# A change to a kernel

A Trainium2 kernel in Tile for eight cores. Each change is traced through the code before it is run; then its result is given, and at the end why.

## The inputs

From the reference program:

~~~python
kernel_name = 'mk_decoder_postln_d1_seqx_r8_aa621c'
~~~

The reference program's inputs, by name, type and shape, before any split over the cores:

~~~text
x: bfloat16 [64, 64, 256]
ctx_1024: bfloat16 [64, 64, 128]
fside_BxSx2_0: bfloat16 [64, 64, 2]
L0_attn_Wq: bfloat16 [256, 256]
L0_attn_bq: bfloat16 [256]
L0_attn_Wk: bfloat16 [256, 256]
L0_attn_bk: bfloat16 [256]
L0_attn_Wv: bfloat16 [256, 256]
L0_attn_bv: bfloat16 [256]
L0_attn_Wo: bfloat16 [256, 256]
L0_attn_bo: bfloat16 [256]
L0_xattn_Wq: bfloat16 [256, 256]
L0_xattn_Wkv: bfloat16 [128, 512]
L0_xattn_Wout: bfloat16 [256, 256]
L0_xattn_bout: bfloat16 [256]
L0_ffn_w_gate: bfloat16 [1024, 256]
L0_ffn_w_up: bfloat16 [1024, 256]
L0_ffn_w_down: bfloat16 [256, 1024]
~~~

## The kernel

This version passes the check below.

~~~python
import math
import ml_dtypes
import numpy as np
from concourse import mybir
from concourse.kernels.custom_comms.operand import get_peer_info
from concourse.libnrt import PhysicalAddress, logical_to_physical_core_id
BF = mybir.dt.bfloat16
F32 = mybir.dt.float32
ACT = mybir.ActivationFunctionType
ALU = mybir.AluOpType
SH = ("core_a", "core_b", "hbm")
def input_shard_spec():
    return {
        "x": (SH, None, None),
        "ctx_1024": (SH, None, None),
        "fside_BxSx2_0": (SH, None, None),
    }
def _const_tables():
    p = np.arange(128)
    ident = np.eye(128, dtype=np.float32)
    start = 2 ** (-(2 ** (-(math.log2(16) - 3))))
    slopes = [start * start**i for i in range(16)]
    k = p % 64
    q = np.arange(64)
    bias = np.zeros((128, 8, 64), np.float32)
    for pair in range(8):
        for par in range(2):
            rows = slice(64 * par, 64 * par + 64)
            kk = k[rows][:, None]
            bias[rows, pair, :] = np.where(kk <= q[None, :], -4 * slopes[2 * pair + par] * (q[None, :] - kk), -1e5)
    mask = np.zeros((128, 8), np.float32)
    for par in range(2):
        mask[:, par] = (p // 16) % 2 == par
    for c in range(4):
        mask[:, 2 + c] = (p // 8) % 4 == c
    ones_s = np.zeros((128, 32), np.float32)
    ones_s[:64, :16] = 1
    ones_s[64:, 16:] = 1
    ones_x = np.zeros((128, 2, 32), np.float32)
    for ab in range(2):
        ones_x[:64, ab, 16 * ab : 16 * ab + 8] = 1
        ones_x[64:, ab, 16 * ab + 8 : 16 * ab + 16] = 1
    avg = np.full((128, 128), 1.0 / 256, np.float32)
    cm = np.zeros((128, 2, 256), np.float32)
    for ft in range(2):
        cm[:, ft, :] = -1.0 / 256
        cm[p, ft, ft * 128 + p] += 1.0
    sel = np.zeros((128, 2, 128), np.float32)
    for a in range(2):
        for h in range(2):
            for t in range(2):
                cols = np.arange(128) % 8 == a * 4 + h * 2 + t
                sel[a * 2 + h, 0, cols] = 1.0
                sel[4 + a * 2 + h, 1, cols] = -1.0 if t == 0 else 1.0
    one = np.concatenate([ident, mask, bias.reshape(128, 512)], axis=1).astype(ml_dtypes.bfloat16)
    two = np.concatenate(
        [ones_s, ones_x.reshape(128, 64), avg, cm.reshape(128, 512), sel.reshape(128, 256)], axis=1
    ).astype(ml_dtypes.bfloat16)
    small = np.zeros((128, 12), np.float32)
    small[:, 0:6] = mask[:, 0:6]
    small[:, 6] = 1e-5
    for rg in range(4):
        small[:, 8 + rg] = p // 32 == rg
    ind = np.zeros((32, 16, 128), np.float32)
    for n in range(16):
        ind[2 * n, n, :64] = 1
        ind[2 * n + 1, n, 64:] = 1
    return one, two, small, ind.reshape(32, 2048).astype(ml_dtypes.bfloat16)
def kernel(tc, ins, outs):
    nc = tc.nc
    one_np, two_np, small_np, ind_np = _const_tables()
    one_d = nc.inline_tensor(one_np, name="tbl_one")
    two_d = nc.inline_tensor(two_np, name="tbl_two")
    small_d = nc.inline_tensor(small_np, name="tbl_small")
    ind_d = nc.inline_tensor(ind_np, name="tbl_ind")
    out = outs[0]
    x2d = ins["x"].rearrange("b s e -> (b s) e")
    c2d = ins["ctx_1024"].rearrange("b s e -> (b s) e")
    f2d = ins["fside_BxSx2_0"].rearrange("b s e -> (b s) e")
    halves = range(2)
    with tc.sbuf_pool(name="sb", bufs=1) as sb, tc.sbuf_pool(name="wk", bufs=2) as wk, tc.psum_pool(
        name="ps", bufs=1
    ) as ps:
        def unit(name):
            return ps.tile([128, 2, 512], F32, name=name, tag="u", bufs=4)
        xT = sb.tile([128, 2, 512], BF, name="xT")
        wqT = sb.tile([128, 2, 256], BF, name="wqT")
        wkT = sb.tile([128, 2, 256], BF, name="wkT")
        wvT = sb.tile([128, 2, 256], BF, name="wvT")
        cT = sb.tile([128, 1, 512], BF, name="cT")
        wxoT = sb.tile([128, 2, 256], BF, name="wxoT")
        wgT = sb.tile([128, 2, 1024], BF, name="wgT")
        wuT = sb.tile([128, 2, 1024], BF, name="wuT")
        wdT = sb.tile([128, 8, 256], BF, name="wdT")
        one = sb.tile([128, 648], BF, name="one")
        two = sb.tile([128, 992], BF, name="two")
        small = sb.tile([128, 12], F32, name="small")
        pos = sb.tile([128, 4, 2], BF, name="pos")
        wo = sb.tile([128, 2, 256], BF, name="wo")
        wxq = sb.tile([128, 2, 256], BF, name="wxq")
        wkv = sb.tile([128, 1, 512], BF, name="wkv")
        bcol = sb.tile([128, 4, 2], BF, name="bcol")
        nc.scalar.dma_start(out=pos[:], in_=f2d.rearrange("(i p) a -> p i a", p=128))
        nc.scalar.dma_start(out=one[:], in_=one_d[:, :])
        nc.gpsimd.dma_start(out=bcol[:, 0, :], in_=ins["L0_attn_bq"].rearrange("(t p) -> p t", p=128))
        nc.gpsimd.dma_start(out=small[:], in_=small_d[:, :])
        nc.sync.dma_start_transpose(xT[:], x2d)
        nc.sync.dma_start_transpose(wqT[:], ins["L0_attn_Wq"][:, :])
        nc.sync.dma_start_transpose(wkT[:], ins["L0_attn_Wk"][:, :])
        nc.sync.dma_start_transpose(wvT[:], ins["L0_attn_Wv"][:, :])
        nc.sync.dma_start(out=two[:], in_=two_d[:, :])
        nc.sync.dma_start(out=wkv[:, 0, :], in_=ins["L0_xattn_Wkv"][:, :])
        nc.sync.dma_start_transpose(cT[:], c2d)
        nc.sync.dma_start(out=wo[:], in_=ins["L0_attn_Wo"].rearrange("(t p) o -> p t o", p=128))
        nc.sync.dma_start(out=wxq[:], in_=ins["L0_xattn_Wq"].rearrange("(t p) o -> p t o", p=128))
        nc.sync.dma_start_transpose(wxoT[:], ins["L0_xattn_Wout"][:, :])
        nc.sync.dma_start_transpose(wgT[:], ins["L0_ffn_w_gate"][:, :])
        nc.sync.dma_start_transpose(wuT[:], ins["L0_ffn_w_up"][:, :])
        nc.sync.dma_start_transpose(wdT[:], ins["L0_ffn_w_down"][:, :])
        for i, nm in enumerate(["L0_attn_bv", "L0_attn_bo", "L0_xattn_bout"]):
            nc.gpsimd.dma_start(out=bcol[:, 1 + i, :], in_=ins[nm].rearrange("(t p) -> p t", p=128))
        ident = one[:, 0:128]
        bmask = one[:, 128:136]
        abias = one[:, 136:648].rearrange("p (t r q) -> p t r q", t=2, r=4)
        ones_s = two[:, 0:32]
        ones_x = two[:, 32:96].rearrange("p (a c) -> p a c", a=2)
        avg = two[:, 96:224]
        cm = two[:, 224:736].rearrange("p (t o) -> p t o", t=2)
        sel = two[:, 736:992].rearrange("p (c o) -> p c o", c=2)
        eps = small[:, 6:7]
        warm = sb.tile([128, 512], BF, name="warm")
        nc.vector.memset(warm[:], 0.0)
        vbd = [sb.tile([128, 4, 8, 32], BF, name=f"vbd{h}") for h in halves]
        vx = [sb.tile([128, 4, 768], BF, name=f"vx{h}") for h in halves]
        brow = sb.tile([128, 2, 256], BF, name="brow")
        onesr = sb.tile([128, 256], BF, name="onesr")
        mhalf = sb.tile([128, 2], F32, name="mhalf")
        nc.vector.memset(vbd[0][:], 0.0)
        nc.vector.memset(vbd[1][:], 0.0)
        nc.vector.memset(brow[:], 0.0)
        nc.gpsimd.memset(onesr[:], 1.0)
        nc.gpsimd.memset(mhalf[:], -0.5)
        for h in halves:
            nc.gpsimd.memset(vx[h][:], 0.0)
        pw = unit("pw")
        for i in range(9):
            nc.tensor.matmul(pw[:, i % 2, :], warm[:, 0:128], warm[:], start=True, stop=True)
        turn = sb.tile([128, 4, 2, 2, 2], F32, name="turn")
        whole = sb.tile([128, 32], F32, name="whole")
        trg = sb.tile([128, 4, 8], BF, name="trg")
        for c, phase in ((0, 0.25), (1, 0.0)):
            for k, freq in ((0, 1.0), (1, 0.01)):
                nc.vector.tensor_scalar(
                    turn[:, :, c, :, k], pos[:], freq / (2 * math.pi), phase, op0=ALU.mult, op1=ALU.add
                )
        turnf = turn[:].rearrange("p i c a k -> p (i c a k)")
        MAGIC = 12582912.0
        nc.vector.tensor_scalar(whole[:], turnf, MAGIC, -MAGIC, op0=ALU.add, op1=ALU.add)
        nc.vector.tensor_tensor(turnf, turnf, whole[:], op=ALU.subtract)
        nc.scalar.activation(trg[:].rearrange("p i c -> p (i c)"), turnf, ACT.Sin, scale=6.283185)
        tc.keep_in_program_order(nc.scalar.preload_act_table_set("natural_log_exp_and_others"))
        qT = [sb.tile([128, 2, 256], BF, name=f"qT{h}") for h in halves]
        kbd = [sb.tile([128, 2, 4, 2, 64], BF, name=f"kbd{h}") for h in halves]
        kxbd = [sb.tile([128, 2, 4, 4, 64], BF, name=f"kxbd{h}") for h in halves]
        qr = [sb.tile([128, 2, 256], BF, name=f"qr{h}") for h in halves]
        x1T = [sb.tile([128, 2, 256], BF, name=f"x1T{h}") for h in halves]
        x2T = [sb.tile([128, 2, 256], BF, name=f"x2T{h}") for h in halves]
        cs = sb.tile([128, 2, 512], BF, name="cs")
        woc = sb.tile([128, 2, 256], BF, name="woc")
        wxoc = sb.tile([128, 2, 256], BF, name="wxoc")
        mine = sb.tile([128, 4, 256], BF, name="mine")
        acc = sb.tile([128, 2, 8], F32, name="acc")
        okm = sb.tile([128, 16], BF, name="okm")
        flag = sb.tile([1, 1], mybir.dt.int32, name="flag")
        gt = [sb.tile([128, 8, 256], BF, name=f"gt{h}") for h in halves]
        trT = sb.tile([8, 512], BF, name="trT")
        wk2 = sb.tile([128, 1, 256], BF, name="wk2")
        wxq2 = sb.tile([128, 2, 256], BF, name="wxq2")
        def swap_pairs(w2, w):
            a = w2.rearrange("p t (f c) -> p t f c", c=2)
            b = w.rearrange("p t (f c) -> p t f c", c=2)
            nc.gpsimd.tensor_copy(a[:, :, :, 0], b[:, :, :, 1])
            nc.gpsimd.tensor_copy(a[:, :, :, 1], b[:, :, :, 0])
        swap_pairs(wk2[:], wkv[:, :, 0:256])
        swap_pairs(wxq2[:], wxq[:])
        ops = {}
        R = {}
        neg = {}
        LIMIT = 2.0**50
        def op(eng, name, *deps):
            def add(fn):
                ops[name] = (eng, deps, fn)
                return fn
            return add
        def mm(out, lhsT, rhs, first, last):
            nc.tensor.matmul(out, lhsT, rhs, start=first, stop=last, skip_group_check=True)
        def two_col(ap):
            return ap.rearrange("p (t s) -> p t s", t=2)
        @op("P", "tr")
        def _():
            pt = R["tr"] = unit("ptr")
            for i in range(4):
                mm(pt[0:8, 0, 128 * i : 128 * i + 128], trg[:, i, :], ident, True, True)
        @op("A", "trT", "tr")
        def _():
            nc.scalar.activation(trT[:], R["tr"][0:8, 0, :], ACT.Copy)
        @op("P", "pc", "trT")
        def _():
            pc = R["pc"] = unit("pc")
            for c in range(2):
                mm(pc[:, c, :], sel[0:8, c, :], trT[:], True, True)
        @op("A", "cs", "pc")
        def _():
            nc.scalar.activation(cs[:], R["pc"][:], ACT.Copy)
        def centred(name, w, wc):
            @op("P", name)
            def _():
                pw = R[name] = unit("pw" + name)
                for it in range(2):
                    for ot in range(2):
                        mm(pw[:, 0, 256 * it : 256 * it + 256], w[:, ot, 128 * it : 128 * it + 128], cm[:, ot, :], ot == 0, ot == 1)
            @op("V", name + "c", name)
            def _():
                nc.vector.tensor_copy(wc[:].rearrange("p t o -> p (t o)"), R[name][:, 0, :])
        centred("wo", wo, woc)
        centred("wx", wxoT, wxoc)
        @op("P", "br", "woc")
        def _():
            pb = R["br"] = unit("pbr")
            for kt in range(2):
                mm(pb[0:1, 0, 0:256], bcol[:, 1, kt : kt + 1], woc[:, kt, :], kt == 0, False)
            for kt in range(2):
                mm(pb[0:1, 0, 0:256], bcol[:, 2, kt : kt + 1], cm[:, kt, :], False, kt == 1)
            for kt in range(2):
                mm(pb[0:1, 0, 256:512], bcol[:, 3, kt : kt + 1], cm[:, kt, :], kt == 0, kt == 1)
        @op("V", "brc", "br")
        def _():
            nc.vector.tensor_copy(brow[0:1, :, :].rearrange("p t o -> p (t o)"), R["br"][0:1, 0, :])
        @op("V", "cmp", *[H + n for H in "AB" for n in ("e0", "e1", "r", "x0e", "x1e", "x2e", "x3e", "R")])
        def _():
            nc.vector.tensor_scalar(okm[:], acc[:].rearrange("p h k -> p (h k)"), LIMIT, None, op0=ALU.is_le)
        @op("P", "fl", "cmp")
        def _():
            fl = R["fl"] = unit("fl")
            mm(fl[0:1, 0, 0:16], onesr[:, 0:1], okm[:], True, True)
        @op("V", "flc", "fl")
        def _():
            nc.vector.tensor_reduce(flag[:], R["fl"][0:1, 0, 0:16], axis=mybir.AxisListType.X, op=ALU.min)
        def row_max(h, cross):
            nh = 32 if cross else 16
            src = qr[h] if cross else qT[h]
            qm = wk.tile([128, 4, 2, 256], BF, name="qm", bufs=1)
            for rg in range(4):
                nc.vector.tensor_scalar(qm[:, rg, :, :], src[:], small[:, 8 + rg : 9 + rg], None, op0=ALU.mult)
            mx = wk.tile([64, 4, nh], F32, name="mx", bufs=1, tag=f"mx{nh}")
            for b in range(4):
                cols = slice(64 * b, 64 * b + 64)
                if cross:
                    for ft in range(2):
                        u = unit("um")
                        for rg in range(4):
                            mm(
                                u[0:64, rg // 2, 256 * (rg % 2) : 256 * (rg % 2) + 256],
                                qm[:, rg, ft, cols],
                                kxbd[h][:, ft, b, :, :],
                                True,
                                True,
                            )
                        nc.vector.tensor_reduce(
                            mx[:, b, 16 * ft : 16 * ft + 16],
                            u[0:64, :, :].rearrange("p t (e k) -> p (t e) k", k=64),
                            axis=mybir.AxisListType.X,
                            op=ALU.max,
                        )
                else:
                    u = unit("um")
                    for ft in range(2):
                        for rg in range(4):
                            o = u[0:64, ft, 128 * rg : 128 * rg + 128]
                            mm(o, abias[:, ft, rg, :], ident, True, False)
                            mm(o, qm[:, rg, ft, cols], kbd[h][:, ft, b, :, :], False, True)
                    nc.vector.tensor_reduce(
                        mx[:, b, :],
                        u[0:64, :, :].rearrange("p t (e k) -> p (t e) k", k=64),
                        axis=mybir.AxisListType.X,
                        op=ALU.max,
                    )
            hi = wk.tile([64, 4, nh], BF, name="hi", bufs=1, tag=f"hi{nh}")
            lo = wk.tile([64, 4, nh], BF, name="lo", bufs=1, tag=f"lo{nh}")
            nc.vector.tensor_scalar(hi[:], mx[:], -1.0, None, op0=ALU.mult)
            nc.vector.scalar_tensor_tensor(lo[:], mx[:], -1.0, hi[:], op0=ALU.mult, op1=ALU.subtract)
            shifts = []
            for nm, t in (("hiT", hi), ("loT", lo)):
                u = unit("ut")
                for b in range(4):
                    mm(u[0:nh, 0, 64 * b : 64 * b + 64], t[:, b, :], ident[0:64, 0:64], True, True)
                tt = wk.tile([nh, 256], BF, name=nm, bufs=1, tag=f"{nm}{nh}")
                nc.vector.tensor_copy(tt[:], u[0:nh, 0, 0:256])
                shifts.append(tt)
            neg[h, int(cross)] = shifts
        def exact_softmax():
            ind = R["ind"] = sb.tile([32, 16, 128], BF, name="ind")
            nc.scalar.dma_start(out=ind[:].rearrange("p n c -> p (n c)"), in_=ind_d[:, :])
            for H in "AB":
                h = "AB".index(H)
                row_max(h, False)
                for n in "s0 e0 s1 e1 o ln r at wp w sq av lv n1 Q Qr".split():
                    ops[H + n][2]()
                row_max(h, True)
                for n in "x0 x0e x1 x1e x2 x2e x3 x3e O0 O1 LN R AT WP W SQ AV LV n2".split():
                    ops[H + n][2]()
                R[H].pop("y", None)
                for n in "g0 m0 u0 g1 m1 u1 g2 m2 u2 g3 m3 u3 d0 d1 st0 st1 y0 y1".split():
                    ops[H + n][2]()
        ENG = {"P": mybir.EngineType.PE, "A": mybir.EngineType.Activation, "V": mybir.EngineType.DVE}
        for e in ENG:
            op(e, "if" + e, "flc", "wxc")(None)
        def half_ops(h):
            H = "AB"[h]
            tok = slice(256 * h, 256 * h + 256)
            def hop(eng, name, *deps):
                return op(eng, H + name, *[d[1:] if d[0] == "*" else H + d for d in deps])
            r = R[H] = {}
            for nm, w in (("q", wqT), ("k", wkT)):
                @hop("P", nm)
                def _(nm=nm, w=w):
                    pp = r[nm] = unit("p" + nm)
                    for ft in range(2):
                        for kt in range(2):
                            mm(pp[:, ft, 0:256], w[:, kt, 128 * ft : 128 * ft + 128], xT[:, kt, tok], kt == 0, kt == 1)
            @hop("V", "qe", "q")
            def _():
                for ft in range(2):
                    nc.vector.tensor_scalar(qT[h][:, ft, :], r["q"][:, ft, 0:256], bcol[:, 0, ft : ft + 1], None, op0=ALU.add)
            @hop("A", "kc", "k")
            def _():
                kc = r["kc"] = wk.tile([128, 2, 256], BF, name="kc")
                nc.scalar.activation(kc[:], r["k"][:, :, 0:256], ACT.Copy)
            @hop("V", "kb", "kc")
            def _():
                for par in range(2):
                    nc.vector.tensor_scalar(
                        kbd[h][:, :, :, par, :],
                        r["kc"][:].rearrange("p t (b s) -> p t b s", b=4),
                        small[:, par : par + 1],
                        None,
                        op0=ALU.mult,
                    )
            @hop("P", "v")
            def _():
                pv = r["v"] = unit("pv")
                for b in range(4):
                    t0 = 256 * h + 64 * b
                    for kt in range(2):
                        for par in range(2):
                            mm(
                                pv[64 * par : 64 * par + 64, 0, 128 * b : 128 * b + 128],
                                xT[:, kt, t0 : t0 + 64],
                                wvT[:, kt, :].rearrange("p (r z c) -> p r z c", z=2, c=16)[:, :, par, :],
                                kt == 0,
                                kt == 1,
                            )
            @hop("V", "ve", "v")
            def _():
                for par in range(2):
                    nc.vector.tensor_copy(
                        vbd[h][64 * par : 64 * par + 64, :, :, 16 * par : 16 * par + 16],
                        r["v"][64 * par : 64 * par + 64, 0, :].rearrange("p (b r c) -> p b r c", b=4, c=16),
                    )
            for rp in range(2):
                @hop("P", f"s{rp}", "qe", "kb")
                def _(rp=rp):
                    s = r["s", rp] = unit("s")
                    for g in range(2):
                        mm(
                            s[:, g, :].rearrange("p (t b q) -> p t b q", t=2, b=4),
                            ident,
                            abias[:, :, 2 * rp + g, :].unsqueeze(2).broadcast_to([128, 2, 4, 64]),
                            True,
                            False,
                        )
                        for ft in range(2):
                            for t in neg.get((h, 0), ()):
                                mm(s[:, g, 256 * ft : 256 * ft + 256], R["ind"][0:16, 4 * ft + 2 * rp + g, :], t[:], False, False)
                    for ft in range(2):
                        for b in range(4):
                            for g in range(2):
                                rows = slice(32 * (2 * rp + g), 32 * (2 * rp + g) + 32)
                                mm(
                                    s[:, g, 256 * ft + 64 * b : 256 * ft + 64 * b + 64],
                                    kbd[h][rows, ft, b, :, :],
                                    qT[h][rows, ft, 64 * b : 64 * b + 64],
                                    False,
                                    True,
                                )
                @hop("A", f"e{rp}", f"s{rp}")
                def _(rp=rp):
                    pt = r["pt", rp] = wk.tile([128, 2, 512], BF, name="pt", bufs=8)
                    nc.scalar.activation(pt[:], r["s", rp][:], ACT.Exp, scale=0.25, accum_out=acc[:, h, rp : rp + 1])
            @hop("P", "o", "ve", "e0", "e1")
            def _():
                pol = r["pol"] = unit("pol")
                for rg in range(4):
                    mm(pol[32 * rg : 32 * rg + 32, 1, :], ones_s, r["pt", rg // 2][:, rg % 2, :], True, True)
                for ft in range(2):
                    for b in range(4):
                        for rg in range(4):
                            mm(
                                pol[32 * rg : 32 * rg + 32, 0, 256 * ft + 64 * b : 256 * ft + 64 * b + 64],
                                vbd[h][:, b, 4 * ft + rg, :],
                                r["pt", rg // 2][:, rg % 2, 256 * ft + 64 * b : 256 * ft + 64 * b + 64],
                                True,
                                True,
                            )
            for ft in range(2):
                @hop("P", f"O{ft}", "ve", f"x{2 * ft}e", f"x{2 * ft + 1}e", "vxe")
                def _(ft=ft):
                    if ft == 0:
                        r["POL"] = unit("pol")
                    pol = r["POL"]
                    for z in range(2):
                        for rg in range(4):
                            mm(
                                pol[32 * rg : 32 * rg + 32, 1, 256 * ft : 256 * ft + 256],
                                ones_x[:, z, :],
                                r["PT", ft, rg // 2][:, rg % 2, 256 * z : 256 * z + 256],
                                z == 0,
                                z == 1,
                            )
                    for b in range(4):
                        for z in range(2):
                            for rg in range(4):
                                w0 = (4 * ft + rg) * 96 + 32 * z
                                mm(
                                    pol[32 * rg : 32 * rg + 32, 0, 256 * ft + 64 * b : 256 * ft + 64 * b + 64],
                                    vx[h][:, b, w0 : w0 + 32],
                                    r["PT", ft, rg // 2][:, rg % 2, 256 * z + 64 * b : 256 * z + 64 * b + 64],
                                    z == 0,
                                    z == 1,
                                )
            for up in range(2):
                c = (lambda t: t.upper()) if up else (lambda t: t)
                pk = "POL" if up else "pol"
                dst = (x2T if up else x1T)[h]
                @hop("A", c("ln"), "O1" if up else "o")
                def _(pk=pk, up=up):
                    ln = r["ln", up] = wk.tile([128, 512], F32, name="ln")
                    nc.scalar.activation(ln[:], r[pk][:, 1, :], ACT.Ln)
                @hop("A", c("r"), c("ln"))
                def _(up=up):
                    rr = r["r", up] = wk.tile([128, 512], F32, name="r")
                    nc.scalar.activation(
                        rr[:], r["ln", up][:], ACT.Exp, scale=-1.0, accum_out=acc[:, h, 6 + up : 7 + up]
                    )
                @hop("V", c("at"), c("r"))
                def _(up=up, pk=pk):
                    at = r["at", up] = wk.tile([128, 2, 256], BF, name="at")
                    nc.vector.tensor_tensor(
                        at[:].rearrange("p t s -> p (t s)"), r[pk][:, 0, :], r["r", up][:], op=ALU.mult
                    )
                @hop("P", c("wp"), "*brc", *(["n1"] if up else []))
                def _(up=up):
                    pz = r["pz", up] = unit("pz")
                    for o in range(2):
                        z = pz[:, 0, 256 * o : 256 * o + 256]
                        mm(z, brow[:, up, 128 * o : 128 * o + 128], onesr[:], o == 0, False)
                        if up:
                            mm(z, ident, x1T[h][:, o, :], False, False)
                        else:
                            for kt in range(2):
                                mm(z, cm[:, kt, 128 * o : 128 * o + 128], xT[:, kt, tok], False, False)
                @hop("P", c("w"), c("wp"), c("at"), "*wxc" if up else "*woc")
                def _(up=up):
                    for o in range(2):
                        z = r["pz", up][:, 0, 256 * o : 256 * o + 256]
                        for kt in range(2):
                            mm(z, (wxoc if up else woc)[:, kt, 128 * o : 128 * o + 128], r["at", up][:, kt, :], False, kt == 1)
                @hop("A", c("sq"), c("w"))
                def _(up=up):
                    sq = r["sq", up] = wk.tile([128, 512], BF, name="sq")
                    nc.scalar.activation(sq[:], r["pz", up][:, 0, :], ACT.Square)
                @hop("P", c("av"), c("sq"))
                def _(up=up):
                    for ft in range(2):
                        mm(r["pz", up][:, 1, 0:256], avg, r["sq", up][:, 256 * ft : 256 * ft + 256], ft == 0, ft == 1)
                @hop("A", c("lv"), c("av"))
                def _(up=up):
                    lv = wk.tile([128, 256], F32, name="lv")
                    nc.scalar.activation(lv[:], r["pz", up][:, 1, 0:256], ACT.Ln, bias=eps)
                    rs = r["rs", up] = wk.tile([128, 256], F32, name="rs")
                    nc.scalar.activation(rs[:], lv[:], ACT.Exp, scale=-0.5)
                @hop("V", "n2" if up else "n1", c("lv"))
                def _(up=up, dst=dst):
                    nc.vector.tensor_tensor(
                        dst[:],
                        two_col(r["pz", up][:, 0, :]),
                        r["rs", up][:].unsqueeze(1).broadcast_to([128, 2, 256]),
                        op=ALU.mult,
                    )
            @hop("P", "Q", "n1")
            def _():
                pq = r["Q"] = unit("pqx")
                for c, w in ((0, wxq), (1, wxq2)):
                    for o in range(2):
                        for kt in range(2):
                            mm(pq[:, c, 256 * o : 256 * o + 256], w[:, kt, 128 * o : 128 * o + 128], x1T[h][:, kt, :], kt == 0, kt == 1)
            @hop("P", "K")
            def _():
                pp = r["K"] = unit("pkx")
                for c, w in ((0, wkv), (1, wk2)):
                    for ft in range(2):
                        mm(pp[:, c, 256 * ft : 256 * ft + 256], w[:, 0, 128 * ft : 128 * ft + 128], cT[:, 0, tok], True, True)
            def rope(dst, pq):
                t1 = wk.tile([128, 2, 256], BF, name="t1")
                t2 = wk.tile([128, 2, 256], BF, name="t2")
                for t, c in ((t1, 0), (t2, 1)):
                    nc.vector.tensor_tensor(
                        t[:], two_col(pq[:, c, :]), cs[:, c, tok].unsqueeze(1).broadcast_to([128, 2, 256]), op=ALU.mult
                    )
                nc.vector.tensor_tensor(dst[:], t1[:], t2[:], op=ALU.add)
            @hop("V", "Qr", "Q", "*cs")
            def _():
                rope(qr[h], r["Q"])
            @hop("V", "Kr", "K", "*cs")
            def _():
                kr = r["kr"] = wk.tile([128, 2, 256], BF, name="kr")
                rope(kr, r["K"])
            @hop("V", "Kb", "Kr")
            def _():
                for c in range(4):
                    nc.vector.tensor_scalar(
                        kxbd[h][:, :, :, c, :],
                        r["kr"][:].rearrange("p t (b s) -> p t b s", b=4),
                        small[:, 2 + c : 3 + c],
                        None,
                        op0=ALU.mult,
                    )
            @hop("P", "vx")
            def _():
                pv = r["vx"] = unit("pvx")
                for b in range(4):
                    t0 = 256 * h + 64 * b
                    for par in range(2):
                        mm(
                            pv[64 * par : 64 * par + 64, 0, 128 * b : 128 * b + 128],
                            cT[:, 0, t0 : t0 + 64],
                            wkv[:, 0, 256:512].rearrange("p (r z c) -> p r z c", z=2, c=8)[:, :, par, :],
                            True,
                            True,
                        )
            @hop("V", "vxe", "vx")
            def _():
                for par in range(2):
                    nc.vector.tensor_copy(
                        vx[h][64 * par : 64 * par + 64, :, :].rearrange("p b (q c) -> p b q c", c=48)[
                            :, :, :, 8 * par : 8 * par + 8
                        ],
                        r["vx"][64 * par : 64 * par + 64, 0, :].rearrange("p (b q c) -> p b q c", b=4, c=8),
                    )
            for n in range(4):
                ft, rp = divmod(n, 2)
                @hop("P", f"x{n}", "Qr", "Kb")
                def _(ft=ft, rp=rp):
                    s = r["S", ft, rp] = unit("s")
                    shifts = neg.get((h, 1), ())
                    for g in range(2):
                        if shifts:
                            mm(s[:, g, :], warm[:, 0:128], warm[:], True, False)
                        for z in range(2):
                            for t in shifts:
                                n = 2 * (4 * ft + 2 * rp + g) + z
                                mm(s[:, g, 256 * z : 256 * z + 256], R["ind"][:, n, :], t[:], False, False)
                    for z in range(2):
                        for b in range(4):
                            for g in range(2):
                                rows = slice(32 * (2 * rp + g), 32 * (2 * rp + g) + 32)
                                mm(
                                    s[:, g, 256 * z + 64 * b : 256 * z + 64 * b + 64],
                                    kxbd[h][rows, ft, b, 2 * z : 2 * z + 2, :],
                                    qr[h][rows, ft, 64 * b : 64 * b + 64],
                                    not shifts,
                                    True,
                                )
                @hop("A", f"x{n}e", f"x{n}")
                def _(ft=ft, rp=rp):
                    pt = r["PT", ft, rp] = wk.tile([128, 2, 512], BF, name="pt", bufs=8)
                    k = 2 + 2 * ft + rp
                    nc.scalar.activation(
                        pt[:], r["S", ft, rp][:], ACT.Exp, scale=1.0 / math.sqrt(8.0), accum_out=acc[:, h, k : k + 1]
                    )
            for c2 in range(4):
                @hop("P", f"g{c2}", "n2")
                def _(c2=c2):
                    pgu = r["g", c2] = unit("pgu")
                    for k, w in enumerate((wgT, wuT)):
                        for c in range(2):
                            hc = 2 * c2 + c
                            for kt in range(2):
                                mm(
                                    pgu[:, k, 256 * c : 256 * c + 256],
                                    w[:, kt, 128 * hc : 128 * hc + 128],
                                    x2T[h][:, kt, :],
                                    kt == 0,
                                    kt == 1,
                                )
                @hop("A", f"m{c2}", f"g{c2}")
                def _(c2=c2):
                    sg = r["sg", c2] = wk.tile([128, 512], BF, name="sg", bufs=4)
                    nc.scalar.activation(sg[:], r["g", c2][:, 0, :], ACT.Silu)
                @hop("V", f"u{c2}", f"m{c2}")
                def _(c2=c2):
                    nc.vector.tensor_tensor(
                        gt[h][:, 2 * c2 : 2 * c2 + 2, :].rearrange("p c s -> p (c s)"),
                        r["sg", c2][:],
                        r["g", c2][:, 1, :],
                        op=ALU.mult,
                    )
            for i in range(2):
                ts = slice(128 * i, 128 * i + 128)
                @hop("P", f"d{i}", "u0", "u1", "u2", "u3")
                def _(i=i, ts=ts):
                    if "y" not in r:
                        r["y"] = unit("py")
                    y = r["y"][:, i, 0:256]
                    for hc in range(8):
                        mm(y, gt[h][:, hc, ts], wdT[:, hc, :], hc == 0, hc == 7)
                        if hc == 0:
                            for ft in range(2):
                                mm(y[:, 128 * ft : 128 * ft + 128], x2T[h][:, ft, ts], ident, False, False)
                @hop("V", f"st{i}", f"d{i}")
                def _(i=i):
                    st = wk.tile([128, 6], F32, name="st")
                    mv = r["mv", i] = wk.tile([128, 2], F32, name="mv", bufs=4)
                    ve = wk.tile([128, 1], F32, name="ve")
                    rs3 = r["rs3", i] = wk.tile([128, 1], F32, name="rs3", bufs=4)
                    nc.vector.bn_stats(st[:], r["y"][:, i, 0:256])
                    nc.vector.bn_aggr(mv[:], st[:])
                    nc.vector.tensor_scalar(ve[:], mv[:, 1:2], 1e-5, None, op0=ALU.add)
                    nc.gpsimd.tensor_tensor(rs3[:], ve[:], mhalf[:, 0:1], op=ALU.pow)
                @hop("V", f"y{i}", f"st{i}")
                def _(i=i):
                    nc.vector.tensor_scalar(
                        mine[:, 2 * h + i, :],
                        r["y"][:, i, 0:256],
                        r["mv", i][:, 0:1],
                        r["rs3", i][:],
                        op0=ALU.subtract,
                        op1=ALU.mult,
                    )
        for h in halves:
            half_ops(h)
        order = {
            "P": "Bq Aq Ak tr Bk Av As1 Bv pc As0 wo AK Bs1 Ao br Bs0 Awp Aw BK wx Aav Bo Bwp AQ Bw Avx Bav Ax2 Ax0 "
            "BQ Ax3 Bvx Ax1 Bx1 Bx3 Bx0 Bx2 AO0 AO1 BO0 BO1 AWP AW BWP fl AAV BW BAV ifP Ag2 Ag0 Ag3 Bg1 Bg2 Ag1 "
            "Bg3 Bg0 Ad0 Ad1 Bd0 Bd1",
            "A": "Akc trT Bkc Ae1 cs Ae0 Be1 Aln Ar Be0 Asq Alv Bln Br Bsq Blv Ax2e Ax0e Ax3e Ax1e Bx1e Bx3e Bx0e "
            "Bx2e ALN AR BLN BR ASQ ALV BSQ BLV ifA Am2 Am3 Am0 Bm1 Bm2 Am1 Bm3 Bm0",
            "V": "Bqe Aqe Akb Ave Bve Bkb woc AKr brc Aat AKb BKr An1 wxc Bat AQr BKb Bn1 Avxe BQr Bvxe AAT cmp BAT "
            "flc An2 Bn2 ifV Au2 Au3 Au0 Bu1 Bu2 Au1 Bu3 Bu0 Ast0 Ast1 Ay0 Ay1 Bst0 Bst1 By0 By1",
        }
        todo = {e: o.split() for e, o in order.items()}
        assert sorted(sum(todo.values(), [])) == sorted(ops), set(ops) ^ set(sum(todo.values(), []))
        every = sb.tile([128, 8, 4, 256], BF, name="every")
        out_v = out.rearrange("b s e -> (b s) e").rearrange("(r i p) e -> p r i e", r=8, p=128)
        def emit(ready, until):
            lists = {e: list(todo[e]) for e in todo}
            while any(t and t[0] not in until for t in lists.values()):
                n0 = len(ready)
                for e in "PAV":
                    t = lists[e]
                    while t and t[0] not in until and all(d in ready for d in ops[t[0]][1]):
                        ops[t[0]][2]()
                        ready.add(t.pop(0))
                assert len(ready) > n0, {e: t[:1] for e, t in lists.items()}
            return lists
        def deliver(cc, h, entry):
            tl = slice(2 * h, 2 * h + 2)
            for arm in tc.SwitchCoreId([mybir.EngineType.Pool, mybir.EngineType.SP], n=256):
                rank = arm.logical % 8
                base = arm.logical - rank
                root = PhysicalAddress.from_phys(logical_to_physical_core_id(base, arm.node_id_4), node_id=arm.node_id_4)
                if rank:
                    pa = PhysicalAddress.from_phys(int(arm) % 128, node_id=arm.node_id_4)
                    peer = get_peer_info(pa, root)
                    cc.remote_dma(
                        every[:, rank, tl, :],
                        mine[:, tl, :],
                        remote_sem=cc.sems[h],
                        pid=peer.peer_pid,
                        routing_id=peer.peer_routing_id,
                        dma_engine_mask=peer.peer_dma_mask,
                    )
                else:
                    if entry:
                        cc.wait_entry_barrier(synchronizes=[every[:]])
                    total = 0
                    for r in range(1, 8):
                        pa = PhysicalAddress.from_phys(logical_to_physical_core_id(base + r, arm.node_id_4), node_id=arm.node_id_4)
                        total += bin(get_peer_info(pa, root).peer_dma_mask).count("1")
                    cc.wait_inc(cc.sems[h], total, acquire=[every[:, 1:8, tl, :]])
                    nc.sync.dma_start(out=out_v[:, 0, tl, :], in_=mine[:, tl, :])
                    for i in (2 * h, 2 * h + 1):
                        nc.sync.dma_start(out=out_v[:, 1:8, i, :], in_=every[:, 1:8, i, :])
        def send(cc, h):
            deliver(cc, h, h == 0)
        with tc.collective(replica_groups=[list(range(8))], shared_outs=[every[:]], sems=2) as cc:
            with tc.manual_schedule(engines=set(ENG.values())):
                done = set()
                rest = emit(done, ("ifP", "ifA", "ifV"))
                for e in "PAV":
                    assert rest[e].pop(0) == "if" + e
                    done.add("if" + e)
                    todo[e] = rest[e]
                seen = nc.values_load(flag[0:1, 0:1], min_val=0, max_val=128)
                with tc.If(seen == 128, preferred_fallthrough_block=True) as cmp:
                    rest = emit(done, ("By0", "By1", "Bst0", "Bst1"))
                    send(cc, 0)
                    todo = rest
                    emit(done, ())
                    send(cc, 1)
                with cmp.Else():
                    exact_softmax()
                    for h in halves:
                        send(cc, h)
~~~

## The check

Each version is built for the chip and then run in the instruction-level simulator with its race detector on. The run must end, and the outputs must be finite and agree with the reference within bounds. A version can fail by a data race, a semaphore race, a deadlock, NaN or inf, wrong values, a read of memory that it has not written, or a refusal by the build. The simulator fills memory that was never written with NaN and refuses most reads of bytes that still belong to an earlier tile. Tile gives a tile its slot at its first write; tiles of one tag take their slots in the order in which the code first writes them, while other ready work may be reordered; a deadlock over slots is found when the kernel is built. The race detector takes semaphore waits and drains, with what follows from them, as order. Queue order serves between TensorE's matmuls and transposes, except in the row-tile case below; on another engine it does not order a compute instruction's write after an earlier compute instruction's read, whatever the distance. It also counts as data races, when nothing orders them, two engines on one PSUM bank and 32-partition quadrant, reads included; two matmuls from different row tiles of one tiling mode into one bank and quadrant; and two Pool instructions in which different Q7 cores both read or both write the same 16 partitions, the cores being counted from each operand's start partition. A wait on an engine's compute instruction covers its earlier compute instructions. Most reads of SBUF or PSUM bytes last written under another tensor's name are refused, padding included.

## Change 1, to the kernel above

~~~diff
--- before.py
+++ after.py
@@ -712,7 +712,7 @@
                     done.add("if" + e)
                     todo[e] = rest[e]
                 seen = nc.values_load(flag[0:1, 0:1], min_val=0, max_val=128)
-                with tc.If(seen == 128, preferred_fallthrough_block=True) as cmp:
+                with tc.If(seen == 127, preferred_fallthrough_block=True) as cmp:
                     rest = emit(done, ("By0", "By1", "Bst0", "Bst1"))
                     send(cc, 0)
                     todo = rest
~~~

### Trace

1. One hunk. `tc.If(seen == 128, ...)` becomes `tc.If(seen == 127, ...)`. It touches only the compare constant on the loaded `flag`. No tile, tag, semaphore, shape or index changes; both arms were already built.

2. What is `seen`? `okm` is [128,16], 1 where `acc <= LIMIT`. The `acc` columns are 0,1 (e0,e1), 2..5 (x0e..x3e), 6 (r), 7 (R), for two halves, so all 16 are written. `mm(fl[0:1, 0, 0:16], onesr[:, 0:1], okm[:], True, True)` counts over 128 partitions, and the minimum goes to `flag`. With every sum at or below 2^50, every count is 128. Ordinary inputs give 128, and 127 needs exactly one partition failing in the worst column. So the old test takes the body; the new one takes `cmp.Else()`. 127 lies inside `min_val=0, max_val=128`, so the build has nothing to object to.

3. Does Else leave out delivery? It runs `exact_softmax()` and then `send(cc, h)` for h=0,1. h=0 passes `entry` True, and each half uses its own `cc.sems[h]` with the same `total`. Both arms send h=0 and h=1 in this same way, so senders and receiver match whichever arm each of the eight cores takes. This closes.

4. Are the values meant to be right? `row_max(h, False)` puts the bias into u[0:64, ft, 128*rg:...] with start True, then adds qm·kbd. Each group is finished before the next start clears the bank's bits. The max gives index 8*ft+2*rg+par, 16 columns. `ind[2*n, n, :64]` and `ind[2*n+1, n, 64:]` with n = 4*ft+rg select rows 2n and 2n+1: the same index. hi+lo carries −max in two bf16 pieces. For cross, n = 2*(4*ft+rg)+z gives rows 2n, 2n+1 up to 31: 32 rows, matching nh=32. The softmax is unchanged by the shift, so values agree.

5. Are there unwritten reads? `ind` is loaded whole by a DMA before use; `kbd`, `vbd`, `kxbd`, `vx`, `cs`, `qT` were written before the branch. `qr`, `x1T`, `x2T` and `gt` are rewritten before use in this arm. `R[H].pop("y", None)` makes d0 take a new tile rather than the body's. Nothing stale is found.

6. Are the TensorE writes in the added shift step ordered? Take `s0`, rp=0, with `neg[(0,0)]` set. Bank g first gets `ident` with K=128. Then `mm(s[:, g, 256 * ft : ...], R["ind"][0:16, ...], t[:], False, False)`: lhsT and rhs start at partition 0 with K=16, one 32-row strip, row tile 0, M=128. The score matmuls then take `rows = slice(32 * (2 * rp + g), ...)`.

7. First trips: the shifts for g=0 go to bank 0 (four matmuls), those for g=1 to bank 1 (four). First scores: g=0 rows 0:32, row tile 0, bank 0, same tile as the shift. Next g=1, rows 32:64, row tile 32, bank 1, all four quadrants, columns 0:64. Bank 1 was just written by shifts from row tile 0. For `s1`, rg is 2 and 3: row tiles 64 and 96 against row tile 0 in both banks. Both are 32-row tiles of one mode.

8. Does anything order them? No other engine's result stands between: `t`, `kbd` and `qT` are ready beforehand. The Trainium skill's PSUM page says different row tiles may not access one bank at the same time, that software must synchronise them, and that such writes into one bank and quadrant raise the collision error. The check states queue order does not serve across row tiles.

9. Does the body avoid this? Without shifts, `for t in neg.get((h, 0), ())` is empty: bank g meets the K=128 matmul and one row tile. So the conflict appears only in Else. The `x` operations repeat it: `R["ind"][:, n, :]` has K=32 at row 0, then `kxbd[h][rows...]` at rows 32*rg; the `warm` matmul stands before the shifts, not between.

10. Weighing: the constant diverts the run to the fallback, whose arithmetic, delivery and initialisation hold up. Its first shifted score tile, `s0` bank 1, puts row tile 0 and row tile 32 into the same quadrants unordered. The remaining uncertainty is whether the K=16 matmul is placed as a 32-row tile, and whether the drawn inputs really give 128. The forecast is a data race at this place.

Verdict before the run: it fails with a data race (chance of passing: 36 in 100).

### Result

The version failed with a data race.

~~~text
concourse.bass_interp.WorkerRaceCondition: Worker process crashed during simulation: 1 (exit code 1), 2 (exit code 1), 3 (exit code 1), 4 (exit code 1), 5 (exit code 1), 6 (exit code 1), 7 (exit code 1), 8 (exit code 1)
Worker 1 raised bass_rust.PsumBankConflict: PSUM bank conflict (core 0): PE WRITE(s_1992) and the earlier PE WRITE(s_1992) both use PSUM bank 5, partitions 0-31, and nothing orders them: the earlier instruction is PE instruction #1352 and engine PE is only synchronized with PE instructions through #1332. PSUM collision: two Tensor Engine matmuls from different row tiles (stationary operands at SBUF partitions 0 and 32, tiling mode 32x128) write the same PSUM bank quadrant (partitions 0-127 and 0-127) without ordering. The PE array runs different row tiles of one tiling mode concurrently; on tr [cut]
Prior Instruction I-2002 :  PE Matmult out=[dt.float32@s_1992_set+768:[[1024, 128], [1, 256]]] in=[dt.bfloat16@loT_1990_set:[[256, 16], [1, 256]], dt.bfloat16@ind_1894_set+640:[[2048, 16], [1, 128]]] start_tensor_calc=False stop_tensor_calc=False tile_size=(32, 128) tile_position=(0, 0) ldweights=False  layer=timed_kernel
Current Instruction I-2004 :  PE Matmult out=[dt.float32@s_1992_set+512:[[1024, 128], [1, 64]]] in=[dt.bfloat16@qT0_177_set+16384:[[512, 32], [1, 64]], dt.bfloat16@kbd0_179_set+32768:[[1024, 32], [1, 128]]] start_tensor_calc=False stop_tensor_calc=True tile_size=(32, 128) tile_position=(32, 0) ldweights=False  layer=timed_kernel
Prior Instruction Traceback:
File "kernel.py", line 722, in kernel
exact_softmax()
File "kernel.py", line 308, in exact_softmax
ops[H + n][2]()
File "kernel.py", line 384, in _
mm(s[:, g, 256 * ft : 256 * ft + 256], R["ind"][0:16, 4 * ft + 2 * rp + g, :], t[:], False, False)
~~~

## Trying a fix

Steps 6 to 8 found it: `loT` shift I-2002 (+768, tile (0, 0)) and score I-2004 (+512, tile (32, 0)) meet unordered in `s_1992`'s second half, PSUM bank 5. Shifts need all 128 rows, zero-padded, like `ident`; the shared operands mend `x` too. The message is cut.

~~~diff
--- before.py
+++ after.py
@@ -62,9 +62,9 @@
     for rg in range(4):
         small[:, 8 + rg] = p // 32 == rg
-    ind = np.zeros((32, 16, 128), np.float32)
+    ind = np.zeros((128, 16, 128), np.float32)
     for n in range(16):
         ind[2 * n, n, :64] = 1
         ind[2 * n + 1, n, 64:] = 1
-    return one, two, small, ind.reshape(32, 2048).astype(ml_dtypes.bfloat16)
+    return one, two, small, ind.reshape(128, 2048).astype(ml_dtypes.bfloat16)
 def kernel(tc, ins, outs):
     nc = tc.nc
@@ -295,10 +295,11 @@
                 for b in range(4):
                     mm(u[0:nh, 0, 64 * b : 64 * b + 64], t[:, b, :], ident[0:64, 0:64], True, True)
-                tt = wk.tile([nh, 256], BF, name=nm, bufs=1, tag=f"{nm}{nh}")
-                nc.vector.tensor_copy(tt[:], u[0:nh, 0, 0:256])
+                tt = wk.tile([128, 256], BF, name=nm, bufs=1, tag=f"{nm}{nh}")
+                nc.vector.memset(tt[:], 0.0)
+                nc.vector.tensor_copy(tt[0:nh, :], u[0:nh, 0, 0:256])
                 shifts.append(tt)
             neg[h, int(cross)] = shifts
         def exact_softmax():
-            ind = R["ind"] = sb.tile([32, 16, 128], BF, name="ind")
+            ind = R["ind"] = sb.tile([128, 16, 128], BF, name="ind")
             nc.scalar.dma_start(out=ind[:].rearrange("p n c -> p (n c)"), in_=ind_d[:, :])
             for H in "AB":
@@ -382,5 +383,5 @@
                         for ft in range(2):
                             for t in neg.get((h, 0), ()):
-                                mm(s[:, g, 256 * ft : 256 * ft + 256], R["ind"][0:16, 4 * ft + 2 * rp + g, :], t[:], False, False)
+                                mm(s[:, g, 256 * ft : 256 * ft + 256], R["ind"][:, 4 * ft + 2 * rp + g, :], t[:], False, False)
                     for ft in range(2):
                         for b in range(4):
~~~

With K=128 the shifts leave the 32-row mode, and each score bank then sees only one 32-row tile, as in the body that passed. The padding multiplies zero by zero, and `memset` writes it before any read. Bytes per partition stay the same. The new order of `memset`, copy and matmul is for Tile to supply. The fallback arm has not yet been run to its end, so a later fault there may still show. Chance of passing: 85 in 100.

The patched version passed the check.

The pass confirms that the order fault is gone and that the fallback runs to its end with right values; the patched version was not run on a chip. It cures the fault, and 127 stays. It gives up the small shift operands: `ind_d` now brings 128 rows instead of 32. No run tested the `x` shifts alone. "Shifts need all 128 rows" says too much: shift operands placed on the 32 partitions of their bank's score matmuls would also leave one row tile per bank, though no run tried that. "`memset` writes it" holds for `tt` only; `ind`'s padding comes as zeros from the table by DMA.

## Why change 1 failed

The deciding rule stands in the message and on the Trainium skill's PSUM page: matmuls from different row tiles of one tiling mode may not write one bank and quadrant unordered. Before the change the branch on 128 skipped the fallback that holds these shifts, and in the body `neg` is empty. A chip can be harmed where the two writes overlap in time: the page measured error 1004 from four fp32 columns per matmul up.

The trace in hindsight. The forecast was right, and steps 6 to 8 decided it. Step 10's two doubts are settled: the K=16 matmul has `tile_size=(32, 128)` at `(0, 0)`, and the failing instruction comes from `exact_softmax()`, so Else was taken. That alone shows only a count other than 127; it is 128 because the first version passed, and with any other count it would have run the same racing fallback. Step 9's second place, the `x` shifts with K=32, was not reached before the failing version stopped. The patched version does not have it, since `R["ind"][:, n, :]` and `t[:]` there span 128 rows.

To carry over. When a change brings a fallback arm to life, check each PSUM bank and quadrant there for matmuls from different row tiles of one tiling mode that nothing but queue order separates, including ones added by a list that is empty in the usual arm.
